# A change to a kernel

A Trainium2 kernel in raw Bass. Each change is traced through the code before it is run; then its result is given, and at the end why.

## The inputs

From the reference program:

~~~python
kernel_name = 'mk_gnn_resnorm_d2_gnn_r8_3a8b81'
~~~

The reference program's inputs, by name, type and shape:

~~~text
x: float32 [1250, 512]
src: int32 [21250]
dst: int32 [21250]
edge_attr_20: float32 [21250, 20]
edge_attr_3: float32 [21250, 3]
edge_weight: float32 [21250]
L0_gnn_Ws_self: float32 [3, 512, 512]
L0_gnn_Ws_neigh: float32 [3, 512, 512]
L0_gnn_bs: float32 [3, 512]
L1_gnn_W_in2f_s: float32 [128, 128]
L1_gnn_W_in2f_v: float32 [128, 128]
L1_gnn_Wf1: float32 [20, 128]
L1_gnn_bf1: float32 [128]
L1_gnn_Wf2: float32 [128, 768]
L1_gnn_bf2: float32 [768]
L1_gnn_W1_s: float32 [256, 128]
L1_gnn_W1_v: float32 [256, 128]
L1_gnn_W2_s: float32 [128, 128]
L1_gnn_W2_v: float32 [128, 128]
~~~

## The kernel

This version passes the check below. Parts that the changes do not touch are left out, as marked.

~~~python
from contextlib import ExitStack
import concourse.bass as bass
from concourse import mybir
F32 = mybir.dt.float32
F32R = mybir.dt.float32r
BF16 = mybir.dt.bfloat16
I32 = mybir.dt.int32
I16 = mybir.dt.int16
ALU = mybir.AluOpType
ACT = mybir.ActivationFunctionType
AX = mybir.AxisListType
P = 128
LN_EPS = 1e-5
PI = 3.141592653589793
Y0 = (1.0 / (4.0 * PI)) ** 0.5
Y1 = (3.0 / (4.0 * PI)) ** 0.5
REC = 32
C_ONE, C_CUT, C_DIR, C_DST, C_OWN = 20, 21, 22, 25, 26
NF = C_ONE + 1
M_SCALED, M_SA, M_SB, M_VA, M_ALL = 0, 1, 2, 3, 6
N_SUMS = 8
def plan(n_nodes, n_edges):
    nb = -(-n_nodes // P)
    gt = 4
    gsz = gt * P
    groups = (n_edges + nb * (gsz - 1)) // gsz
    groups += 1 - groups % 2
    ep = max(k for k in range(1, P + 1) if n_edges % k == 0)
    return nb, gt, gsz, groups, ep, n_edges // ep
def over_groups(engine, groups, body):
    body(0, 0)
    body(1, 1)
    with engine.Fori(0, (groups - 5) // 2, 1) as i:
        body(2 * i + 2, 0)
        body(2 * i + 3, 1)
    body(groups - 3, 0)
    body(groups - 2, 1)
    body(groups - 1, 0)
def gnn_resnorm(nc, x, src, dst, edge_f, edge_r, edge_w, ws_self, ws_neigh, bs,
                w_in_s, w_in_v, wf1, bf1, w_f2, bf2, w1_s, w1_v, w2_s, w2_v, out):
    N, D = x.shape
    E = src.shape[0]
    LAYERS = ws_self.shape[0]
    C = w_in_s.shape[0]
    K = D // P
    NB, GT, GSZ, G, EP, ET = plan(N, E)
    T = G * GT
    NP = NB * P
    TAIL = N - (NB - 1) * P
    SH = GSZ.bit_length() - 1
    SLICES = [(s, min(s + 512, NP)) for s in range(0, NP, 512)]
    ST = 5
    assert C == P and D == 4 * P and ET % (2 * ST) == 0 and GSZ == 1 << SH and LAYERS == 3
    slots = nc.dram_tensor("edge_slots", (P * T, REC), F32, kind="Internal").ap()
    table = nc.dram_tensor("node_rows", (NP, D), F32, kind="Internal").ap()
    with ExitStack() as ctx:
        def sb(name, shape, dt=F32):
            return ctx.enter_context(nc.sbuf_tensor(name, shape, dt))
        def sem(name):
            return ctx.enter_context(nc.semaphore(name))
        def at(offset, name, shape, dt=F32):
            return nc.alloc_sbuf_tensor_at(name, shape, dt, offset=offset)
        ps = ctx.enter_context(nc.psum_tensor("ps", [P, 8, 512], F32))
        psf = ps[:, :, :].rearrange("p b n -> p (b n)")
        bias = sb("bias", [P, D])
        WIN = sb("WIN", [P, 2, P])
        WF1 = sb("WF1", [P, P], F32R)
        wf1_raw = sb("wf1_raw", [P, P])
        x_in = sb("x_in", [P, 4, D])
        tmp = sb("tmp", [P, 2, 2, D])
# ... lines 71 to 99 left out
        R_AT = -(-nc.sbuf_base // 64) * 64
        R_HT = R_AT + 4 * NB * NP
        R_G = R_HT + 8 * K * NP
        R_WS = R_G + 8 * NB * D
        R_WN = R_WS + 8 * K * D
        R_RAW = R_WN + 8 * K * D
        assert R_RAW + 4 * K * D + 4 * ET <= nc.sbuf_usable_end, (R_RAW + 4 * K * D + 4 * ET, nc.sbuf_usable_end)
        AT = at(R_AT, "AT", [P, NB * NP])
        AT_r = at(R_AT, "AT_r", [P, NB, NP], F32R)
        AT_rounded = AT_r[:, :, :].rearrange("p j n -> p (j n)")
        HT = at(R_HT, "HT", [P, 2, K, NP], F32R)
        GN = at(R_G, "GN", [P, 2, NB, D], F32R)
        Ws = at(R_WS, "Ws", [P, 2, K, D], F32R)
        Wn = at(R_WN, "Wn", [P, 2, K, D], F32R)
        raw = at(R_RAW, "raw", [P, K, D])
# ... lines 115 to 135 left out
        place_lo = ht[:, 13 * ET:14 * ET].bitcast(I32)
        place_hi = ht[:, 14 * ET:15 * ET].bitcast(I32)
        norm = ht[:, 15 * ET:18 * ET]
        SHARE = T // 2
        share = at(R_WS, "share", [P, SHARE * REC])
        oh_dst = at(R_WN, "oh_dst", [P, 4, NP], BF16)
        oh_own = at(R_WN + 8 * NP, "oh_own", [P, 4, P], BF16)
        DH = 5
        deg_hots = at(R_WN, "deg_hots", [EP, DH, NP], BF16)
        degrees = tmp[0:1, :, :, :].rearrange("p a b d -> p (a b d)")[:, 0:NP]
        NC = 1024
        counts_sb = x_in[:, :, :].rearrange("p u n -> p (u n)")
        X = at(R_WN, "X", [P, NB, D])
        XT = at(R_HT + 4 * K * NP, "XT", [P, K, NP])
        TAB = at(R_AT + 4 * K * NP, "TAB", [P, K, NP])
        NA = N_SUMS * P
        agg = at(R_AT, "agg", [P, NB * NA])
        o = R_AT + 4 * NB * NA
        WF = at(o, "WF", [P, 2, 4, P], F32R)
# ... lines 155 to 194 left out
        s = {name: sem(name) for name in (
            "edges_loaded", "x_loaded_0", "x_loaded_1", "x_loaded_2", "x_loaded_3", "weights_loaded",
            "edge_weights_loaded", "raw_loaded", "bias_loaded", "w_hi", "w_split", "pads_written",
            "consts_made", "zeroed", "sort_step", "counts_ready", "blocks_known", "totals_ready", "edge_copied", "norm_sq",
            "norm_ready", "staged", "scattered_0", "scattered_1", "rec_loaded", "rec_split",
            "one_hots", "tile_summed", "block_added", "counts_copied", "counts_added", "deg_hots", "deg_summed", "deg_copied", "deg_ready", "inv_ready",
            "max_ready", "max_turned", "many_ready", "h_turned", "ht_hi", "ht_done", "g_ready", "g_hi",
            "g_done", "dense_ready", "dense_step", "h_ready", "z_ready", "x_turned", "xt_copied", "var_ready", "std_ready", "x1_ready", "table_ready", "table_copied",
            "table_written", "prep", "staged_f", "f_turned", "ft_copied", "hid_ready",
            "hid_abs", "hid_exp", "hid_ln", "hid_done", "w_ready", "msg_ready", "dot_step", "dot_begun", "act_turns", "hid_full", "hid_hi", "vb_hi", "vb_lo", "rec_hi",
            "va_ready", "edges_summed", "agg_added", "agg_zeroed", "filter_prep", "idx_copied",
# ... lines 206 to 208 left out
        block = ctx.enter_context(nc.Block())
        def atleast(eng, semaphore, value):
            if not isinstance(value, int) or value > 0:
                eng.wait_ge(semaphore, value)
        class Chain:
            def __init__(self, eng, semaphore):
                self.eng, self.semaphore, self.n = eng, semaphore, 0
            def __call__(self, instruction):
                instruction.then_inc(self.semaphore, 1)
                self.n += 1
                self.eng.wait_ge(self.semaphore, self.n)
        PREPARED = 11
        SORTED = 24
        HALVES = ET // ST
        @block.sync
        def _(sp):
# ... lines 225 to 228 left out
            sp.dma_start(f_raw, edge_f.rearrange("(p t) c -> p (t c)", p=EP)).then_inc(s["edges_loaded"], 16)
            sp.dma_start(raw[:, :, :], ws_neigh[0, :, :].rearrange("(k p) n -> p k n", p=P)).then_inc(s["raw_loaded"], 16)
            def load_x(b, load):
                n = P if b < NB - 1 else TAIL
                sp.dma_start(x_in[0:n, load % 4, :], x[b * P:b * P + n, :]).then_inc(s[f"x_loaded_{load % 4}"], 16)
            for b in range(4):
                load_x(b, b)
# ... lines 236 to 238 left out
            for i in range(4):
                sp.dma_start(slot_rows[:, i * n:(i + 1) * n], pads[:, :]).then_inc(s["pads_written"], 16)
            sp.wait_ge(s["zeroed"], 3)
            for buf, w in ((WIN[:, 0, :], w_in_s), (WIN[:, 1, :], w_in_v), *((wf1_raw[q:q + NF - 1, :], wf1) for q in range(0, P, 32)),
                           *((wf1_raw[q + NF - 1:q + NF, :], bf1.rearrange("(a f) -> a f", a=1))
                             for q in range(0, P, 32))):
                sp.dma_start(buf, w).then_inc(s["weights_loaded"], 16)
            sp.dma_start(bias[:, :], bs[0:1, :].to_broadcast([P, D])).then_inc(s["bias_loaded"], 16)
            for b in range(4, NB):
                sp.wait_ge(s["h_turned"], b - 3)
                load_x(b, b)
            sp.wait_ge(s["w_split"], 1)
            sp.dma_start(raw[:, :, :], ws_self[0, :, :].rearrange("(k p) n -> p k n", p=P)).then_inc(s["raw_loaded"], 16)
            sp.wait_ge(s["scattered_0"], 16 * ST * (HALVES // 2))
            sp.wait_ge(s["scattered_1"], 16 * ST * (HALVES // 2))
            for i in range(2):
                sp.wait_ge(s["rec_split"], 2 * i)
                sp.dma_start(share[:, :], slot_rows[:, i * SHARE * REC:(i + 1) * SHARE * REC]).then_inc(s["rec_loaded"], 16)
            with sp.Fori(0, LAYERS - 1, 1) as i:
                for u, w in ((0, ws_neigh), (1, ws_self)):
                    sp.wait_ge(s["w_split"], 2 * i + 2 + u)
                    sp.dma_start(raw[:, :, :], w[bass.ds(i + 1, 1), :, :].rearrange("a (k p) n -> p (a k) n", p=P)
                                 ).then_inc(s["raw_loaded"], 16)
                sp.wait_ge(s["dense_step"], 2 * NB * i + 2 * NB)
                sp.dma_start(bias[:, :], bs[bass.ds(i + 1, 1), :].to_broadcast([P, D])).then_inc(s["bias_loaded"], 16)
            for b in range(4):
                load_x(b, NB + b)
            for b in range(4, NB):
                sp.wait_ge(s["z_ready"], b - 3)
                load_x(b, NB + b)
            sp.wait_ge(s["dense_ready"], LAYERS * NB)
            for buf, w in ((rec[:, :], slot_rows), (wf2_raw[:, :], w_f2),
                           (W1[:, 0, :, :], w1_s.rearrange("(f u) c -> f u c", u=2)),
                           (W1[:, 1, :, :], w1_v.rearrange("(f u) c -> f u c", u=2)),
                           (W2[:, 0, :], w2_s), (W2[:, 1, :], w2_v)):
                sp.dma_start(buf, w).then_inc(s["edge_weights_loaded"], 16)
            sp.wait_ge(s["z_ready"], NB)
            sp.dma_start(bf_raw, bf2[0:4 * P].rearrange("(a f) -> a f", a=1).to_broadcast([3, 4 * P])
                         ).then_inc(s["edge_weights_loaded"], 16)
# ... lines 278 to 287 left out
        def _(pool):
# ... lines 289 to 305 left out
            with pool.Fori(0, HALVES // 2, 1) as i:
                for h in range(2):
                    pool.wait_ge(s["staged"], 4 * i + 2 * h + 2)
                    pool.sem_inc(s["turns"], 1)
                    for k in range(ST):
# ... lines 311 to 316 left out
            def add_counts(g, h, counts):
                pool.wait_ge(s["counts_copied"], g + 1)
                atleast(pool, s["counts_added"], g)
                pool.sem_inc(s["turns"], 1)
                b = nc.gpsimd.value_load(group_block[0:1, bass.ds(g, 1)], min_val=0, max_val=NB - 1)
                a = counts[:, bass.ds(b * NP, NC)]
                pool.tensor_tensor(a, a.bitcast(F32), counts_sb[:, h * NC:(h + 1) * NC], ALU.add).then_inc(s["counts_added"], 1)
            too_many = nc.gpsimd.value_load(many[0:1, 0:1], min_val=0, max_val=1)
            with pool.If(too_many):
                over_groups(pool, G, lambda g, h: add_counts(g, h, AT))
            with pool.Else():
                over_groups(pool, G, lambda g, h: add_counts(g, h, AT_rounded))
            pool.wait_ge(s["rec_split"], 5)
            def copy_index(g, h):
                atleast(pool, s["msg_ready"], 16 * (g - 1))
                pool.tensor_copy(gather_idx[:, h, :], dst_idx[:, bass.ds(g * GT, GT)]).then_inc(s["idx_copied"], 1)
                pool.wait_ge(s["idx_copied"], g + 1)
                pool.sem_inc(s["turns"], 1)
            def gather(h, k):
                pool.indirect_dma_start(
                    out=rows[:, h, k, :], out_offset=None, in_=table[:, :],
                    in_offset=bass.IndirectOffsetOnAxis(ap=gather_idx[:, h, k:k + 1], axis=0),
                ).then_inc(gathered[h][k], 16)
# ... lines 340 to 356 left out
            def split_features(g):
                pool.tensor_tensor(rec_f[:, :, 2:4, 0:NF],
                                   rec[:, bass.ds(g * GT * REC, GT * REC)].rearrange("p (k u c) -> p k u c", u=1, c=REC)
                                   [:, :, :, 0:NF].to_broadcast([P, GT, 2, NF]),
                                   rec_hi[:, :, :].rearrange("p k (u c) -> p k u c", u=1).bitcast(F32)
                                   .to_broadcast([P, GT, 2, NF]), ALU.subtract).then_inc(s["staged_f"], 1)
            def split_hidden(g, h):
                pool.wait_ge(s["hid_hi"], g + 1)
                pool.tensor_tensor(hid[:, h, 1, :], h_full, hid[:, h, 0, :].bitcast(F32), ALU.subtract
                                   ).then_inc(s["hid_done"], 1)
# ... lines 367 to 380 left out
        def _(act):
            act.preload_act_table_set("natural_log_exp_and_others")
            er = E_rec.rearrange("p (t c) -> p t c", c=REC)
            act.wait_ge(s["edges_loaded"], 80)
            act.activation(er[:, :, C_DST], dst_i, ACT.Copy).then_inc(s["edge_copied"], 1)
            act.activation(er[:, :, C_CUT], w_raw, ACT.Copy).then_inc(s["edge_copied"], 1)
            act.activation(er[:, :, 0:20], f_raw.rearrange("p (t c) -> p t c", c=20), ACT.Copy).then_inc(s["edge_copied"], 1)
            act.wait_ge(s["norm_sq"], 1)
            act.activation(norm[:, 0:ET], norm[:, ET:2 * ET], ACT.Sqrt).then_inc(s["norm_ready"], 1)
            act.preload_act_table_set("natural_log_exp_and_others")
            def w_hi(w, n):
                act.wait_ge(s["raw_loaded"], 16 * (n + 1))
                act.activation(w[:, 0, :, :], raw[:, :, :], ACT.Copy).then_inc(s["w_hi"], 1)
            def ht_hi(b, done):
                act.wait_ge(s["h_turned"], done + 1)
                act.activation(HT[:, 0, :, b * P:(b + 1) * P], ps[:, b % 2, :].rearrange("p (k n) -> p k n", k=K),
                               ACT.Copy).then_inc(s["ht_hi"], 1)
            def g_hi(b, done):
                act.wait_ge(s["g_ready"], done + 1)
                act.activation(GN[:, 0, b, :], ps[:, 2 + b % 2, :], ACT.Copy).then_inc(s["g_hi"], 1)
            w_hi(Wn, 0)
            act.wait_ge(s["sort_step"], SORTED)
            for b in range(NB):
                ht_hi(b, b)
                g_hi(b, b)
            act.wait_ge(s["deg_summed"], ET)
            act.activation(degrees, psf[0:1, 2048:2048 + NP], ACT.Copy).then_inc(s["deg_copied"], 1)
            def copy_counts(g, h):
                act.wait_ge(s["tile_summed"], GT * (g + 1))
                atleast(act, s["counts_added"], g - 1)
                act.activation(counts_sb[:, h * NC:(h + 1) * NC], psf[:, 1536 * h:1536 * h + NC], ACT.Copy
                               ).then_inc(s["counts_copied"], 1)
            act.wait_ge(s["rec_split"], 5)
            w_hi(Ws, 1)
            over_groups(act, G, copy_counts)
            act.wait_ge(s["tile_summed"], T)
            with act.Fori(0, LAYERS - 1, 1) as i:
                w_hi(Wn, 2 * i + 2)
                for b in range(NB):
                    act.wait_ge(s["dense_step"], 2 * NB * i + 2 * b + 2)
                    act.activation(tmp[:, b % 2, 0, :], tmp[:, b % 2, 1, :], ACT.Relu).then_inc(s["h_ready"], 1)
                    if b >= 1:
                        ht_hi(b - 1, NB * i + NB + b - 1)
                ht_hi(NB - 1, NB * i + 2 * NB - 1)
                w_hi(Ws, 2 * i + 3)
                for b in range(NB):
                    g_hi(b, NB * i + NB + b)
            act.wait_ge(s["var_ready"], 1)
            act.activation(rstd[:, 1, :], rstd[:, 0, :], ACT.Sqrt).then_inc(s["std_ready"], 1)
            act.preload_act_table_set("natural_log_exp_and_others")
            def stage_features(g):
                atleast(act, s["f_turned"], g)
                atleast(act, s["staged_f"], g)
                act.activation(rec_hi[:, :, :],
                               rec[:, bass.ds(g * GT * REC, GT * REC)].rearrange("p (k c) -> p k c", c=REC)[:, :, 0:NF],
                               ACT.Copy).then_inc(s["rec_hi"], 1)
                act.wait_ge(s["rec_hi"], 2 * g + 1)
                act.activation(rec_f[:, :, 0:2, 0:NF], rec_hi[:, :, :].rearrange("p k (u c) -> p k u c", u=1)
                               .bitcast(F32).to_broadcast([P, GT, 2, NF]), ACT.Copy).then_inc(s["rec_hi"], 1)
# ... lines 440 to 453 left out
            def copy_features(g):
                act.wait_ge(s["f_turned"], g + 1)
                atleast(act, s["hid_ready"], g)
                act.activation(f_t, ps[:, 0, :], ACT.Copy).then_inc(s["ft_copied"], 1)
            def hid_1(g):
                act.wait_ge(s["hid_ready"], g + 1)
                act.activation(h_abs, ps[:, 1, :].rearrange("p (u f) -> p u f", f=P), ACT.Abs).then_inc(s["hid_abs"], 1)
                act.wait_ge(s["hid_abs"], g + 1)
                act.activation(h_exp.rearrange("p (u f) -> p u f", f=P), h_abs, ACT.Exp, scale=-1.0).then_inc(s["hid_exp"], 1)
            def hid_2(g):
                act.wait_ge(s["hid_exp"], g + 1)
                act.activation(h_ln, h_exp, ACT.Ln, bias=half[:, :], scale=0.5).then_inc(s["hid_ln"], 1)
            def hid_hi(g, h):
                act.wait_ge(s["hid_full"], g + 1)
                atleast(act, s["w_ready"], GT * (g - 1))
                act.activation(hid[:, h, 0, :], h_full, ACT.Copy).then_inc(s["hid_hi"], 1)
            def gathered_all(g, h):
                return 16 * (g // 2 + 1) if isinstance(g, int) else 8 * g + (16 if h == 0 else 8)
            def begin_dot(g, h, k):
                n = g * GT + k
                act.wait_ge(gathered[h][k], gathered_all(g, h))
                act.sem_inc(s["act_turns"], 1)
                act.activation(dots[:, k, 0, :], rows[:, h, k, P:2 * P], ACT.Copy,
                               scale=rec[:, bass.ds(n * REC + C_DIR, 1)]).then_inc(s["dot_begun"], 1)
            def direct(g, h, k):
                n = g * GT + k
                act.wait_ge(s["msg_ready"], 4 * n + 2)
                act.activation(vb_hi[:, k, :, :], vb[:, k, :, :], ACT.Copy).then_inc(s["vb_hi"], 1)
                for i in range(3):
                    act.activation(msg[:, k, M_VA + i, :], msg[:, k, M_SCALED, :], ACT.Copy,
                                   scale=rec[:, bass.ds(n * REC + C_DIR + i, 1)]).then_inc(s["va_ready"], 1)
# ... lines 485 to 516 left out
            def copy_agg(b):
                act.wait_ge(s["agg_turned"], b + 1)
                if b >= 2:
                    act.wait_ge(s["s_ready"], b - 1)
                for u in range(2):
                    act.activation(agg_t[:, b % 2, 4 * u:4 * u + 4, :],
                                   ps[:, u, :].rearrange("p (m n) -> p m n", m=4), ACT.Copy).then_inc(s["agg_copied"], 1)
# ... lines 524 to 542 left out
        def _(dve):
# ... lines 544 to 603 left out
            assert step.n == SORTED
            def w_lo(w, n):
                dve.wait_ge(s["w_hi"], n + 1)
                v.tensor_tensor(w[:, 1, :, :], raw[:, :, :], w[:, 0, :, :].bitcast(F32), ALU.subtract).then_inc(s["w_split"], 1)
            def ht_lo(b, u, done):
                dve.wait_ge(s["ht_hi"], done + 1)
                v.tensor_tensor(HT[:, 1, :, bass.ds(b * P, P)], ps[:, u, :].rearrange("p (k n) -> p k n", k=K),
                                HT[:, 0, :, bass.ds(b * P, P)].bitcast(F32), ALU.subtract).then_inc(s["ht_done"], 1)
            def g_lo(b, u, done):
                dve.wait_ge(s["g_hi"], done + 1)
                v.tensor_tensor(GN[:, 1, bass.ds(b, 1), :], ps[:, 2 + u:3 + u, :],
                                GN[:, 0, bass.ds(b, 1), :].bitcast(F32), ALU.subtract).then_inc(s["g_done"], 1)
            def stage_edges(i, h):
                atleast(dve, s[f"scattered_{h}"], 16 * ST * i)
                v.tensor_copy(stage[:, h, :, :].rearrange("p k c -> p (k c)"),
                              E_rec[:, bass.ds((i * 2 + h) * (ST * REC), ST * REC)]).then_inc(s["staged"], 1)
                v.tensor_copy(stage_idx[:, h, :], row_i[:, bass.ds((i * 2 + h) * ST, ST)]).then_inc(s["staged"], 1)
            stage_edges(0, 0)
            stage_edges(0, 1)
            w_lo(Wn, 0)
            with v.Fori(0, NB // 2, 1) as i:
                for h in range(2):
                    stage_edges(i + 1, h)
                    ht_lo(2 * i + h, h, 2 * i + h)
                    g_lo(2 * i + h, h, 2 * i + h)
            dve.wait_ge(s["g_ready"], NB)
            dve.wait_ge(s["consts_made"], 9)
            left = HALVES // 2 - NB // 2 - 1
            PER = ET // left // DH * DH
            def degree_hots(t, k):
                atleast(dve, s["deg_summed"], t - DH + 1)
                v.tensor_scalar(deg_hots[:, k % DH, :], iota_n[0:EP, :], E_rec[:, bass.ds(t * REC + C_DST, 1)], None,
                                ALU.is_equal).then_inc(s["deg_hots"], 1)
# ... lines 637 to 645 left out
            for k in range(left * PER, ET):
                degree_hots(k, k)
            dve.wait_ge(s["deg_ready"], 1)
            step(v.tensor_scalar(small[:, 8, :], ps[:, 7, 0:NB], 1.0, None, ALU.max))
            v.reciprocal(inv_deg[:, :], small[:, 8, :]).then_inc(s["inv_ready"], 1)
# ... lines 651 to 660 left out
            step(v.scalar_tensor_tensor(out=pair_block[:, 0:G - 1], in0=group_block[:, 1:G], scalar=16.0,
                                        in1=group_block[:, 0:G - 1], op0=ALU.mult, op1=ALU.add))
            dve.wait_ge(s["scattered_0"], 16 * ST * (HALVES // 2))
            dve.wait_ge(s["scattered_1"], 16 * ST * (HALVES // 2))
            dve.wait_ge(s["many_ready"], 1)
            too_many = v.value_load(many[0:1, 0:1], min_val=0, max_val=1)
            with v.If(too_many):
                v.memset(AT[:, :], 0.0).then_inc(s["prep"], 1)
            with v.Else():
                v.memset(AT_rounded.bitcast(F32), 0.0).then_inc(s["prep"], 1)
            sh = share[:, :].rearrange("p (t c) -> p t c", c=REC)
            for i in range(2):
                dve.wait_ge(s["rec_loaded"], 16 * (i + 1))
                v.tensor_copy(dst_f[:, i * SHARE:(i + 1) * SHARE], sh[:, :, C_DST]).then_inc(s["rec_split"], 1)
                v.tensor_copy(own_f[:, i * SHARE:(i + 1) * SHARE], sh[:, :, C_OWN]).then_inc(s["rec_split"], 1)
            dve.wait_ge(s["rec_split"], 4)
            v.tensor_copy(dst_idx[:, :], dst_f[:, :]).then_inc(s["rec_split"], 1)
            dve.wait_ge(s["prep"], 1)
            w_lo(Ws, 1)
            dve.wait_ge(s["g_ready"], NB)
            def one_hots(g):
                for k in range(GT):
                    t = g * GT + k
                    atleast(dve, s["tile_summed"], t - 3)
                    v.tensor_scalar(oh_dst[:, k % 4, :], iota_n[:, :], dst_f[:, bass.ds(t, 1)], None,
                                    ALU.is_equal).then_inc(s["one_hots"], 1)
                    v.tensor_scalar(oh_own[:, k % 4, :], iota_n[:, 0:P], own_f[:, bass.ds(t, 1)], None,
                                    ALU.is_equal).then_inc(s["one_hots"], 1)
            def add_block(g, h, counts):
                dve.wait_ge(s["tile_summed"], GT * (g + 1))
                atleast(dve, s["block_added"], g)
                b = v.value_load(group_block[0:1, bass.ds(g, 1)], min_val=0, max_val=NB - 1)
                a = counts[:, bass.ds(b * NP + NC, NP - NC)]
                v.tensor_tensor(a, a.bitcast(F32), psf[:, 1536 * h + NC:1536 * h + NP], ALU.add).then_inc(s["block_added"], 1)
            def count_group(g, h, counts):
                one_hots(g)
                if not (isinstance(g, int) and g == 0):
                    add_block(g - 1, 1 - h, counts)
# ... lines 699 to 702 left out
                over_groups(v, G, lambda g, h: count_group(g, h, AT_rounded))
                add_block(G - 1, (G - 1) % 2, AT_rounded)
            dve.wait_ge(s["inv_ready"], 1)
            def combine(l, b):
                dve.wait_ge(s["bias_loaded"], 16 * l + 16)
                dve.wait_ge(s["dense_ready"], l * NB + b + 1)
                pd = 4 + 2 * (b % 2)
                v.scalar_tensor_tensor(out=tmp[:, b % 2, 0, :], in0=ps[:, pd + 1, :], scalar=inv_deg[:, b:b + 1],
                                       in1=bias[:, :], op0=ALU.mult, op1=ALU.add).then_inc(s["dense_step"], 1)
                dve.wait_ge(s["dense_step"], l * (2 * NB) + 2 * b + 1)
                v.tensor_tensor(tmp[:, b % 2, 1, :], tmp[:, b % 2, 0, :], ps[:, pd, :], ALU.add).then_inc(s["dense_step"], 1)
            dve.wait_ge(s["weights_loaded"], 160)
            c = C ** -0.5
            v.tensor_scalar(WIN[:, :, :], WIN[:, :, :], c, None, ALU.mult).then_inc(s["prep"], 1)
            with v.Fori(0, LAYERS - 1, 1) as i:
                w_lo(Wn, 2 * i + 2)
                for b in range(NB):
                    dve.wait_ge(s["h_turned"], NB * i + NB + b - 1 if b >= 2 else NB * i + NB)
                    combine(i, b)
                    if b >= 1:
# ... lines 723 to 725 left out
                for b in range(NB):
                    g_lo(b, b % 2, NB * i + NB + b)
            dve.wait_ge(s["h_turned"], NB * LAYERS)
            for b in range(NB):
                combine(LAYERS - 1, b)
                dve.wait_ge(s["dense_step"], 2 * NB * (LAYERS - 1) + 2 * b + 2)
                load = NB + b
                dve.wait_ge(s[f"x_loaded_{load % 4}"], 16 * (load // 4 + 1))
                v.tensor_tensor(X[:, b, :], x_in[:, load % 4, :], tmp[:, b % 2, 1, :], ALU.add).then_inc(s["z_ready"], 1)
                dve.wait_ge(s["z_ready"], b + 1)
                step(v.bn_stats(stats[:, b, :], X[:, b, :]))
                step(v.bn_aggr(mv[:, b, :], stats[:, b, :]))
            v.tensor_scalar(rstd[:, 0, :], mv[:, :, 1], LN_EPS, None, ALU.add).then_inc(s["var_ready"], 1)
            dve.wait_ge(s["std_ready"], 1)
            step(v.reciprocal(rstd[:, 2, :], rstd[:, 1, :]))
# ... lines 741 to 774 left out
            def finish_hidden(g):
                dve.wait_ge(s["hid_ln"], g + 1)
                atleast(dve, s["hid_hi"], g)
                atleast(dve, s["hid_done"], g)
                v.scalar_tensor_tensor(out=h_full, in0=ps[:, 1, :], scalar=0.0, in1=h_ln,
                                       op0=ALU.max, op1=ALU.add).then_inc(s["hid_full"], 1)
# ... lines 781 to 813 left out
            def add_sums(g, h):
                dve.wait_ge(s["edges_summed"], GT * (g + 1))
                atleast(dve, s["agg_added"], g)
                if isinstance(g, int):
                    b = v.value_load(group_block[0:1, g:g + 1], min_val=0, max_val=NB - 1)
                elif h == 1:
                    two["blocks"] = v.value_load(pair_block[0:1, bass.ds(g, 1)], min_val=0, max_val=17 * (NB - 1))
                    b = (two["blocks"] & 15).with_bounds(min_val=0, max_val=NB - 1)
                else:
                    b = (two["blocks"] >> 4).with_bounds(min_val=0, max_val=NB - 1)
                a = agg[:, bass.ds(b * NA, NA)]
                v.tensor_tensor(a, a, psf[:, (4 + 2 * h) * 512:(6 + 2 * h) * 512], ALU.add).then_inc(s["agg_added"], 1)
            def edge_group(g, h):
                is_first = isinstance(g, int) and g == 0
                is_last = isinstance(g, int) and g == G - 1
                messages(g, h, 0)
                messages(g, h, 1)
                if not is_last:
                    finish_hidden(g + 1)
                messages(g, h, 2)
                if not is_first:
                    add_sums(g - 1, 1 - h)
                messages(g, h, 3)
            over_groups(v, G, edge_group)
            add_sums(G - 1, (G - 1) % 2)
            def softplus(b):
                dve.wait_ge(s["s_step"], 3 * b + 3)
                dve.wait_ge(s["v_copied"], b + 1)
                if b >= 2:
                    dve.wait_ge(s["o_ready"], b - 1)
                v.scalar_tensor_tensor(out=sv[:, b % 2, 0, :], in0=ps[:, 2 + b % 2, 0:P], scalar=0.0,
                                       in1=s_tmp[:, b % 2, 2, :], op0=ALU.max, op1=ALU.add).then_inc(s["sv_ready"], 1)
            def residual(b):
                dve.wait_ge(s["o_ready"], b + 1)
                po = ps[:, 4 + b % 2, :]
                n = b * 4
                v.tensor_tensor(X[:, b, 0:P], X[:, b, 0:P], po[:, 0:P], ALU.add).then_inc(s["z_step"], 1)
                xv = X[:, b, P:].rearrange("p (f i) -> p i f", i=3)
                v.tensor_tensor(xv, xv, po[:, P:].rearrange("p (i f) -> p i f", i=3), ALU.add).then_inc(s["z_step"], 1)
                dve.wait_ge(s["z_step"], n + 2)
                v.bn_stats(stats[:, b, :], X[:, b, :]).then_inc(s["z_step"], 1)
                dve.wait_ge(s["z_step"], n + 3)
                v.bn_aggr(mv[:, b, :], stats[:, b, :]).then_inc(s["z_step"], 1)
# ... lines 857 to 862 left out
            v.tensor_scalar(rstd[:, 0, :], mv[:, :, 1], LN_EPS, None, ALU.add).then_inc(s["var_ready"], 1)
# ... lines 864 to 869 left out
        def _(pe):
# ... lines 871 to 875 left out
            mm(ps[0:EP, 7, 0:NB], lower[0:EP, 0:EP], counts, start=True, stop=True)
            mm(ps[:, 7, 16:16 + NB], ones[0:EP, :], counts, start=True, stop=True).then_inc(s["totals_ready"], 1)
            def turn(source, b, ready):
                for f, a in enumerate(source):
                    last = nc.tensor.transpose(ps[:, b % 2, f * P:(f + 1) * P], a, ident[:, :])
                last.then_inc(s[ready], 1)
            split = ((0, 0), (0, 1), (1, 0))
            def rows_times(bank, b, w):
                for j, (x_part, w_part) in enumerate(split):
                    for f in range(K):
                        last = mm(ps[:, bank, :], HT[:, x_part, f, b * P:(b + 1) * P], w[:, w_part, f, :],
                                  start=(j == 0 and f == 0), stop=(j == 2 and f == K - 1))
                return last
            def times_neighbours(b, done):
                pe.wait_ge(s["ht_done"], done + 1)
                atleast(pe, s["g_done"], done - 1)
                rows_times(2 + b % 2, b, Wn).then_inc(s["g_ready"], 1)
            pe.wait_ge(s["w_split"], 1)
            for b in range(NB + 1):
                if b < NB:
                    pe.wait_ge(s[f"x_loaded_{b % 4}"], 16 * (b // 4 + 1))
                    atleast(pe, s["ht_done"], b - 1)
                    turn([x_in[:, b % 4, f * P:(f + 1) * P] for f in range(K)], b, "h_turned")
                if b >= 1:
                    times_neighbours(b - 1, b - 1)
            def sum_degrees(t, k, first, last):
                pe.wait_ge(s["deg_hots"], t + 1)
                for a, z in SLICES:
                    done = mm(psf[0:1, 2048 + a:2048 + z], ones_bf[0:EP, 0:1], deg_hots[:, k, a:z], start=first, stop=last)
                done.then_inc(s["deg_summed"], 1)
            for k in range(DH):
                sum_degrees(k, k, k == 0, False)
            with pe.Fori(1, ET // DH - 1, 1) as i:
                for k in range(DH):
# ... lines 910 to 913 left out
            for b in range(NB):
                last = mm(ps[:, 7, b:b + 1], degrees[:, b * P:(b + 1) * P], ones[0:1, 0:1], start=True, stop=True)
            last.then_inc(s["deg_ready"], 1)
            pe.wait_ge(s["max_ready"], 1)
            nc.tensor.transpose(ps[0:1, 6, 0:P], small[:, 9, 0:1], ident[:, :]).then_inc(s["max_turned"], 1)
            pe.wait_ge(s["g_done"], NB)
            def count_group(g, h):
                atleast(pe, s["block_added"], g - 1)
                atleast(pe, s["counts_copied"], g - 1)
                for k in range(GT):
                    pe.wait_ge(s["one_hots"], 2 * GT * g + 2 * k + 2)
                    for a, z in SLICES:
                        last = mm(psf[:, 1536 * h + a:1536 * h + z], oh_own[:, k % 4, :], oh_dst[:, k % 4, a:z],
                                  start=(k == 0), stop=(k == GT - 1))
                    last.then_inc(s["tile_summed"], 1)
            over_groups(pe, G, count_group)
            pe.wait_ge(s["many_ready"], 1)
            pe.wait_ge(s["block_added"], G)
            pe.wait_ge(s["counts_added"], G)
            too_many = nc.tensor.value_load(many[0:1, 0:1], min_val=0, max_val=1)
            a_t = AT[:, :].rearrange("p (j n) -> p j n", j=NB)
            def mean_block(bank, b):
                with nc.tensor.If(too_many):
                    for part in range(2):
                        for j in range(NB):
                            mm(ps[:, bank, :], a_t[:, j, b * P:(b + 1) * P], GN[:, part, j, :].bitcast(F32),
                               start=(part == 0 and j == 0), stop=(part == 1 and j == NB - 1))
                with nc.tensor.Else():
                    for part in range(2):
                        for j in range(NB):
                            mm(ps[:, bank, :], AT_r[:, j, b * P:(b + 1) * P], GN[:, part, j, :],
                               start=(part == 0 and j == 0), stop=(part == 1 and j == NB - 1))
            def dense_block(l, b):
                pe.wait_ge(s["dense_step"], l * (2 * NB) + (2 * b - 2 if b >= 2 else 0))
                mean_block(5 + 2 * (b % 2), b)
                rows_times(4 + 2 * (b % 2), b, Ws).then_inc(s["dense_ready"], 1)
            pe.wait_ge(s["w_split"], 2)
            with pe.Fori(0, LAYERS - 1, 1) as i:
                def turn_relu(b):
                    pe.wait_ge(s["h_ready"], NB * i + b + 1)
                    pe.wait_ge(s["ht_done"], NB * i + NB + b - 1)
                    turn([tmp[:, b % 2, 0, f * P:(f + 1) * P] for f in range(K)], b, "h_turned")
                pe.wait_ge(s["g_done"], NB * i + NB)
                pe.wait_ge(s["w_split"], 2 * i + 2)
                for b in range(NB):
                    dense_block(i, b)
                    if b >= 1:
                        turn_relu(b - 1)
                turn_relu(NB - 1)
                pe.wait_ge(s["w_split"], 2 * i + 3)
                for b in range(NB):
                    times_neighbours(b, NB * i + NB + b)
            pe.wait_ge(s["g_done"], NB * LAYERS)
            pe.wait_ge(s["w_split"], 2 * LAYERS)
            for b in range(NB):
                dense_block(LAYERS - 1, b)
# ... lines 970 to 983 left out
            def turn_features(g):
                pe.wait_ge(s["rec_hi"], 2 * g + 2)
                pe.wait_ge(s["staged_f"], g + 1)
                atleast(pe, s["ft_copied"], g)
                for k in range(GT):
                    last = nc.tensor.transpose(ps[:, 0, k * P:(k + 1) * P],
                                               rec_f[:, k, :, :].rearrange("p u c -> p (u c)"), ident[:, :])
                last.then_inc(s["f_turned"], 1)
            def hidden(g):
                pe.wait_ge(s["ft_copied"], g + 1)
                atleast(pe, s["hid_full"], g)
                mm(ps[:, 1, :], WF1[:, :], f_t, start=True, stop=True).then_inc(s["hid_ready"], 1)
            def weights(g, h, k):
                if k == 0:
                    pe.wait_ge(s["hid_done"], g + 1)
                mm(ps[:, 2 + k % 2, :], ones3[:, :], bf3[:, :], start=True, stop=False)
                for j, (h_part, w_part) in enumerate(split):
                    last = mm(ps[:, 2 + k % 2, :], hid[:, h, h_part, k * P:(k + 1) * P], WF[:, w_part, :, :],
                              start=False, stop=(j == 2))
                last.then_inc(s["w_ready"], 1)
# ... lines 1004 to 1047 left out
            def turn_agg(b):
                if b >= 1:
                    pe.wait_ge(s["agg_copied"], 2 * b)
                for m in range(8):
                    last = nc.tensor.transpose(ps[:, m // 4, (m % 4) * P:(m % 4 + 1) * P], ag[:, b, m, :], ident[:, :])
                last.then_inc(s["agg_turned"], 1)
            def mix(b):
                pe.wait_ge(s["agg_copied"], 2 * b + 2)
                if b >= 2:
                    pe.wait_ge(s["sv_ready"], b - 1)
                a = agg_t[:, b % 2, :, :]
                pb = ps[:, 2 + b % 2, :]
                mm(pb[:, 0:P], W1[:, 0, 0, :], a[:, 0, :], start=True, stop=False)
                mm(pb[:, 0:P], W1[:, 0, 1, :], a[:, 1, :], start=False, stop=True)
                mm(pb[:, P:], W1[:, 1, 0, :], a[:, 2:5, :], start=True, stop=False)
                mm(pb[:, P:], W1[:, 1, 1, :], a[:, 5:8, :], start=False, stop=True).then_inc(s["s_ready"], 1)
            def project(b):
                pe.wait_ge(s["sv_ready"], b + 1)
                if b >= 2:
                    pe.wait_ge(s["z_step"], 4 * (b - 1))
                for m in range(4):
                    last = mm(ps[:, 4 + b % 2, m * P:(m + 1) * P], sv[:, b % 2, m, :], W2[:, min(m, 1), :],
                              start=True, stop=True)
                last.then_inc(s["o_ready"], 1)
# ... lines 1072 to 1079 left out
INS = ("x", "src", "dst", "edge_attr_20", "edge_attr_3", "edge_weight",
# ... lines 1081 to 1083 left out
def kernel(**inputs):
# ... lines 1085 to 1089 left out
    for name in INS:
        a = np.ascontiguousarray(inputs[name])
        arrays[f"in_{name}"] = a
        args.append(nc.dram_tensor(f"in_{name}", a.shape, mybir.dt.from_np(a.dtype), kind="ExternalInput").ap())
    shape = inputs["x"].shape
    out = nc.dram_tensor("out", shape, F32, kind="ExternalOutput").ap()
# ... lines 1096 to 1099 left out
~~~

## The check

Each version is built for the chip and then run in the instruction-level simulator with its race detector on. The run must end, and the outputs must be finite and agree with the reference within bounds. A version can fail by a data race, a semaphore race, a deadlock, NaN or inf, wrong values, a read of memory that it has not written, or a refusal by the build. The simulator fills memory that was never written with NaN and refuses most reads of bytes that still belong to an earlier tile.

## Change 1, to the kernel above

~~~diff
--- before.py
+++ after.py
@@ -108,6 +108,7 @@
         AT_r = at(R_AT, "AT_r", [P, NB, NP], F32R)
         AT_rounded = AT_r[:, :, :].rearrange("p j n -> p (j n)")
         HT = at(R_HT, "HT", [P, 2, K, NP], F32R)
+        S0 = at(R_HT + 4 * K * NP, "S0", [P, K, NP])
         GN = at(R_G, "GN", [P, 2, NB, D], F32R)
         Ws = at(R_WS, "Ws", [P, 2, K, D], F32R)
         Wn = at(R_WN, "Wn", [P, 2, K, D], F32R)
@@ -136,8 +137,9 @@
         place_lo = ht[:, 13 * ET:14 * ET].bitcast(I32)
         place_hi = ht[:, 14 * ET:15 * ET].bitcast(I32)
         norm = ht[:, 15 * ET:18 * ET]
-        SHARE = T // 2
-        share = at(R_WS, "share", [P, SHARE * REC])
+        SHARE = T // 4
+        shares = (x_in[:, :, :].rearrange("p u n -> p (u n)")[:, 0:SHARE * REC],
+                  tmp[:, :, :, :].rearrange("p a b n -> p (a b n)")[:, 0:SHARE * REC])
         oh_dst = at(R_WN, "oh_dst", [P, 4, NP], BF16)
         oh_own = at(R_WN + 8 * NP, "oh_own", [P, 4, P], BF16)
         DH = 5
@@ -196,10 +198,10 @@
             "edges_loaded", "x_loaded_0", "x_loaded_1", "x_loaded_2", "x_loaded_3", "weights_loaded",
             "edge_weights_loaded", "raw_loaded", "bias_loaded", "w_hi", "w_split", "pads_written",
             "consts_made", "zeroed", "sort_step", "counts_ready", "blocks_known", "totals_ready", "edge_copied", "norm_sq",
-            "norm_ready", "staged", "scattered_0", "scattered_1", "rec_loaded", "rec_split",
+            "norm_ready", "staged", "scattered_0", "scattered_1", "rec_loaded_0", "rec_loaded_1", "rec_split",
             "one_hots", "tile_summed", "block_added", "counts_copied", "counts_added", "deg_hots", "deg_summed", "deg_copied", "deg_ready", "inv_ready",
             "max_ready", "max_turned", "many_ready", "h_turned", "ht_hi", "ht_done", "g_ready", "g_hi",
-            "g_done", "dense_ready", "dense_step", "h_ready", "z_ready", "x_turned", "xt_copied", "var_ready", "std_ready", "x1_ready", "table_ready", "table_copied",
+            "g_done", "own_ready", "own_copied", "dense_ready", "mean_ready", "dense_step", "h_ready", "z_ready", "x_turned", "xt_copied", "var_ready", "std_ready", "x1_ready", "table_ready", "table_copied",
             "table_written", "prep", "staged_f", "f_turned", "ft_copied", "hid_ready",
             "hid_abs", "hid_exp", "hid_ln", "hid_done", "w_ready", "msg_ready", "dot_step", "dot_begun", "act_turns", "hid_full", "hid_hi", "vb_hi", "vb_lo", "rec_hi",
             "va_ready", "edges_summed", "agg_added", "agg_zeroed", "filter_prep", "idx_copied",
@@ -244,16 +246,19 @@
                              for q in range(0, P, 32))):
                 sp.dma_start(buf, w).then_inc(s["weights_loaded"], 16)
             sp.dma_start(bias[:, :], bs[0:1, :].to_broadcast([P, D])).then_inc(s["bias_loaded"], 16)
+            sp.wait_ge(s["w_split"], 1)
+            sp.dma_start(raw[:, :, :], ws_self[0, :, :].rearrange("(k p) n -> p k n", p=P)).then_inc(s["raw_loaded"], 16)
             for b in range(4, NB):
                 sp.wait_ge(s["h_turned"], b - 3)
                 load_x(b, b)
-            sp.wait_ge(s["w_split"], 1)
-            sp.dma_start(raw[:, :, :], ws_self[0, :, :].rearrange("(k p) n -> p k n", p=P)).then_inc(s["raw_loaded"], 16)
             sp.wait_ge(s["scattered_0"], 16 * ST * (HALVES // 2))
             sp.wait_ge(s["scattered_1"], 16 * ST * (HALVES // 2))
-            for i in range(2):
-                sp.wait_ge(s["rec_split"], 2 * i)
-                sp.dma_start(share[:, :], slot_rows[:, i * SHARE * REC:(i + 1) * SHARE * REC]).then_inc(s["rec_loaded"], 16)
+            sp.wait_ge(s["h_turned"], NB)
+            sp.wait_ge(s["deg_ready"], 1)
+            for i in range(4):
+                if i >= 2:
+                    sp.wait_ge(s["rec_split"], 2 * (i - 1))
+                sp.dma_start(shares[i % 2], slot_rows[:, i * SHARE * REC:(i + 1) * SHARE * REC]).then_inc(s[f"rec_loaded_{i % 2}"], 16)
             with sp.Fori(0, LAYERS - 1, 1) as i:
                 for u, w in ((0, ws_neigh), (1, ws_self)):
                     sp.wait_ge(s["w_split"], 2 * i + 2 + u)
@@ -326,7 +331,7 @@
                 over_groups(pool, G, lambda g, h: add_counts(g, h, AT))
             with pool.Else():
                 over_groups(pool, G, lambda g, h: add_counts(g, h, AT_rounded))
-            pool.wait_ge(s["rec_split"], 5)
+            pool.wait_ge(s["rec_split"], 9)
             def copy_index(g, h):
                 atleast(pool, s["msg_ready"], 16 * (g - 1))
                 pool.tensor_copy(gather_idx[:, h, :], dst_idx[:, bass.ds(g * GT, GT)]).then_inc(s["idx_copied"], 1)
@@ -400,9 +405,20 @@
                 act.activation(GN[:, 0, b, :], ps[:, 2 + b % 2, :], ACT.Copy).then_inc(s["g_hi"], 1)
             w_hi(Wn, 0)
             act.wait_ge(s["sort_step"], SORTED)
+            def copy_own(b):
+                act.wait_ge(s["own_ready"], b + 1)
+                act.activation(S0[:, :, b * P:(b + 1) * P], ps[:, 4 + b % 2, :].rearrange("p (k n) -> p k n", k=K),
+                               ACT.Copy).then_inc(s["own_copied"], 1)
             for b in range(NB):
                 ht_hi(b, b)
                 g_hi(b, b)
+                if b == 1:
+                    act.wait_ge(s["pads_written"], 64)
+                    w_hi(Ws, 1)
+                if b >= 2:
+                    copy_own(b - 2)
+            copy_own(NB - 2)
+            copy_own(NB - 1)
             act.wait_ge(s["deg_summed"], ET)
             act.activation(degrees, psf[0:1, 2048:2048 + NP], ACT.Copy).then_inc(s["deg_copied"], 1)
             def copy_counts(g, h):
@@ -410,8 +426,7 @@
                 atleast(act, s["counts_added"], g - 1)
                 act.activation(counts_sb[:, h * NC:(h + 1) * NC], psf[:, 1536 * h:1536 * h + NC], ACT.Copy
                                ).then_inc(s["counts_copied"], 1)
-            act.wait_ge(s["rec_split"], 5)
-            w_hi(Ws, 1)
+            act.wait_ge(s["rec_split"], 9)
             over_groups(act, G, copy_counts)
             act.wait_ge(s["tile_summed"], T)
             with act.Fori(0, LAYERS - 1, 1) as i:
@@ -621,11 +636,15 @@
             stage_edges(0, 0)
             stage_edges(0, 1)
             w_lo(Wn, 0)
-            with v.Fori(0, NB // 2, 1) as i:
+            def split_blocks(i):
                 for h in range(2):
                     stage_edges(i + 1, h)
                     ht_lo(2 * i + h, h, 2 * i + h)
                     g_lo(2 * i + h, h, 2 * i + h)
+            split_blocks(0)
+            w_lo(Ws, 1)
+            with v.Fori(1, NB // 2, 1) as i:
+                split_blocks(i)
             dve.wait_ge(s["g_ready"], NB)
             dve.wait_ge(s["consts_made"], 9)
             left = HALVES // 2 - NB // 2 - 1
@@ -668,15 +687,14 @@
                 v.memset(AT[:, :], 0.0).then_inc(s["prep"], 1)
             with v.Else():
                 v.memset(AT_rounded.bitcast(F32), 0.0).then_inc(s["prep"], 1)
-            sh = share[:, :].rearrange("p (t c) -> p t c", c=REC)
-            for i in range(2):
-                dve.wait_ge(s["rec_loaded"], 16 * (i + 1))
+            for i in range(4):
+                sh = shares[i % 2].rearrange("p (t c) -> p t c", c=REC)
+                dve.wait_ge(s[f"rec_loaded_{i % 2}"], 16 * (i // 2 + 1))
                 v.tensor_copy(dst_f[:, i * SHARE:(i + 1) * SHARE], sh[:, :, C_DST]).then_inc(s["rec_split"], 1)
                 v.tensor_copy(own_f[:, i * SHARE:(i + 1) * SHARE], sh[:, :, C_OWN]).then_inc(s["rec_split"], 1)
-            dve.wait_ge(s["rec_split"], 4)
+            dve.wait_ge(s["rec_split"], 8)
             v.tensor_copy(dst_idx[:, :], dst_f[:, :]).then_inc(s["rec_split"], 1)
             dve.wait_ge(s["prep"], 1)
-            w_lo(Ws, 1)
             dve.wait_ge(s["g_ready"], NB)
             def one_hots(g):
                 for k in range(GT):
@@ -703,6 +721,7 @@
                 over_groups(v, G, lambda g, h: count_group(g, h, AT_rounded))
                 add_block(G - 1, (G - 1) % 2, AT_rounded)
             dve.wait_ge(s["inv_ready"], 1)
+            dve.wait_ge(s["own_copied"], NB)
             def combine(l, b):
                 dve.wait_ge(s["bias_loaded"], 16 * l + 16)
                 dve.wait_ge(s["dense_ready"], l * NB + b + 1)
@@ -710,11 +729,14 @@
                 v.scalar_tensor_tensor(out=tmp[:, b % 2, 0, :], in0=ps[:, pd + 1, :], scalar=inv_deg[:, b:b + 1],
                                        in1=bias[:, :], op0=ALU.mult, op1=ALU.add).then_inc(s["dense_step"], 1)
                 dve.wait_ge(s["dense_step"], l * (2 * NB) + 2 * b + 1)
-                v.tensor_tensor(tmp[:, b % 2, 1, :], tmp[:, b % 2, 0, :], ps[:, pd, :], ALU.add).then_inc(s["dense_step"], 1)
+                blocks = lambda a: a.rearrange("p (k n) -> p k n", k=K)
+                own = S0[:, :, b * P:(b + 1) * P] if isinstance(l, int) and l == 0 else blocks(ps[:, pd, :])
+                v.tensor_tensor(blocks(tmp[:, b % 2, 1, :]), blocks(tmp[:, b % 2, 0, :]), own, ALU.add
+                                ).then_inc(s["dense_step"], 1)
             dve.wait_ge(s["weights_loaded"], 160)
             c = C ** -0.5
             v.tensor_scalar(WIN[:, :, :], WIN[:, :, :], c, None, ALU.mult).then_inc(s["prep"], 1)
-            with v.Fori(0, LAYERS - 1, 1) as i:
+            for i in range(LAYERS - 1):
                 w_lo(Wn, 2 * i + 2)
                 for b in range(NB):
                     dve.wait_ge(s["h_turned"], NB * i + NB + b - 1 if b >= 2 else NB * i + NB)
@@ -890,6 +912,10 @@
                 pe.wait_ge(s["ht_done"], done + 1)
                 atleast(pe, s["g_done"], done - 1)
                 rows_times(2 + b % 2, b, Wn).then_inc(s["g_ready"], 1)
+            def times_own(b):
+                pe.wait_ge(s["w_split"], 2)
+                atleast(pe, s["own_copied"], b - 1)
+                rows_times(4 + b % 2, b, Ws).then_inc(s["own_ready"], 1)
             pe.wait_ge(s["w_split"], 1)
             for b in range(NB + 1):
                 if b < NB:
@@ -898,11 +924,16 @@
                     turn([x_in[:, b % 4, f * P:(f + 1) * P] for f in range(K)], b, "h_turned")
                 if b >= 1:
                     times_neighbours(b - 1, b - 1)
+                if b >= 3:
+                    times_own(b - 3)
+            times_own(NB - 2)
+            times_own(NB - 1)
             def sum_degrees(t, k, first, last):
                 pe.wait_ge(s["deg_hots"], t + 1)
                 for a, z in SLICES:
                     done = mm(psf[0:1, 2048 + a:2048 + z], ones_bf[0:EP, 0:1], deg_hots[:, k, a:z], start=first, stop=last)
                 done.then_inc(s["deg_summed"], 1)
+            pe.wait_ge(s["own_copied"], NB)
             for k in range(DH):
                 sum_degrees(k, k, k == 0, False)
             with pe.Fori(1, ET // DH - 1, 1) as i:
@@ -932,23 +963,28 @@
             pe.wait_ge(s["counts_added"], G)
             too_many = nc.tensor.value_load(many[0:1, 0:1], min_val=0, max_val=1)
             a_t = AT[:, :].rearrange("p (j n) -> p j n", j=NB)
-            def mean_block(bank, b):
+            def mean_block(bank, b, ready):
                 with nc.tensor.If(too_many):
                     for part in range(2):
                         for j in range(NB):
-                            mm(ps[:, bank, :], a_t[:, j, b * P:(b + 1) * P], GN[:, part, j, :].bitcast(F32),
-                               start=(part == 0 and j == 0), stop=(part == 1 and j == NB - 1))
+                            last = mm(ps[:, bank, :], a_t[:, j, b * P:(b + 1) * P], GN[:, part, j, :].bitcast(F32),
+                                      start=(part == 0 and j == 0), stop=(part == 1 and j == NB - 1))
+                    last.then_inc(s[ready], 1)
                 with nc.tensor.Else():
                     for part in range(2):
                         for j in range(NB):
-                            mm(ps[:, bank, :], AT_r[:, j, b * P:(b + 1) * P], GN[:, part, j, :],
-                               start=(part == 0 and j == 0), stop=(part == 1 and j == NB - 1))
+                            last = mm(ps[:, bank, :], AT_r[:, j, b * P:(b + 1) * P], GN[:, part, j, :],
+                                      start=(part == 0 and j == 0), stop=(part == 1 and j == NB - 1))
+                    last.then_inc(s[ready], 1)
             def dense_block(l, b):
-                pe.wait_ge(s["dense_step"], l * (2 * NB) + (2 * b - 2 if b >= 2 else 0))
-                mean_block(5 + 2 * (b % 2), b)
-                rows_times(4 + 2 * (b % 2), b, Ws).then_inc(s["dense_ready"], 1)
+                atleast(pe, s["dense_step"], l * (2 * NB) + (2 * b - 2 if b >= 2 else 0))
+                if l == 0:
+                    mean_block(5 + 2 * (b % 2), b, "dense_ready")
+                else:
+                    mean_block(5 + 2 * (b % 2), b, "mean_ready")
+                    rows_times(4 + 2 * (b % 2), b, Ws).then_inc(s["dense_ready"], 1)
             pe.wait_ge(s["w_split"], 2)
-            with pe.Fori(0, LAYERS - 1, 1) as i:
+            for i in range(LAYERS - 1):
                 def turn_relu(b):
                     pe.wait_ge(s["h_ready"], NB * i + b + 1)
                     pe.wait_ge(s["ht_done"], NB * i + NB + b - 1)
~~~

### Trace

1. Hunks in order.
- `S0` is a new F32 view at `R_HT + 4*K*NP`.
- `share` in `R_WS` becomes two `shares`, in `x_in` and `tmp`, with `SHARE = T // 4`.
- New semaphores: `rec_loaded_0/1`, `own_ready`, `own_copied`, `mean_ready`.
- SP: the `ws_self[0]` load moves before the later x loads. Record loads wait for `h_turned` NB and `deg_ready`, in four trips.
- Pool: the threshold 5 becomes 9.
- ACT: `copy_own` from banks 4 and 5, and `w_hi(Ws, 1)` moves to b == 1.
- DVE: the first `split_blocks` is peeled, `w_lo(Ws, 1)` moves, four record trips, `combine` reads `S0` in layer 0, and the layer loop is unrolled.
- PE: `times_own`, a wait before `sum_degrees`, increments inside the If branches, layer 0 without the Ws product, and the layer loop unrolled.

2. Does `S0` destroy live data? `HT` is `[P, 2, K, NP]` of four bytes, so its part 1 starts at `R_HT + 4*K*NP` and spans 4*K*NP bytes. `S0` is exactly `HT[:, 1]`, and `S0[:, :, b*P:(b+1)*P]` is the lo part of block b. Its readers are `times_neighbours(b)` and `times_own(b)`. In PE program order the first comes at trip b+1 and the second at trip b+3 or in the tail. `copy_own(b)` waits for `own_ready` b+1, set by the last matmul of `times_own(b)`. The Trainium skill's TensorE page states that matmuls start and end in program order, so both readers have finished. While block b is overwritten, PE may read b+1, whose columns are disjoint.

3. Who overwrites `S0` before `combine(0, b)` reads it? The next writer is the layer-0 `ht_lo` of the same block. It needs `ht_hi` of that block, which needs `h_turned`, then `h_ready`, then `dense_step` 2b+2. That last value comes from the add that reads `S0`. The call line is in the left-out lines 723 to 725, but the chain runs through waits in the helpers. ACT's `S0` writes precede DVE's reads by `dve.wait_ge(s["own_copied"], NB)`.

4. Own-product handshake, with NB = 10 as an example.
- PE trip 3: `turn(3)`, neighbours 2, `times_own(0)`, which needs `w_split` 2. Trip 4 runs own 1, trip 5 runs own 2 with `own_copied` ≥ 1, trip 10 runs own 7, and the tail runs 8 and 9.
- ACT b = 2 does `ht_hi(2)`, `g_hi(2)`, `copy_own(0)`. `g_hi(2)` needs `g_ready` 3, set by PE at trip 3 before own 0.
- ACT b = 3 needs `h_turned` 4, set at trip 3 before own 0, and `g_ready` 4 from trip 4. That trip needs `ht_done` 4, from DVE.
- The last: `times_own(9)` needs `own_copied` 8, set by `copy_own(7)`, which needs `own_ready` 8, already issued.

Each block appears once on either side, and no cycle forms.

5. Could the early Ws load jam the start? SP waits for `w_split` 1, made by DVE's `w_lo(Wn, 0)` before any turn; PE's turns wait for the same value. ACT performs `w_hi(Ws, 1)` after `g_hi(1)`, which needs `g_ready` 2 from PE trip 2. That trip needs `ht_done` 2, from DVE's `split_blocks(0)`. DVE reaches `w_lo(Ws, 1)` afterwards, and needs only `w_hi` 2. `raw_loaded` 32 depends on the SP load, issued before SP waits for any new turn. PE trip 3 finds `w_split` 2 in turn. The queue orders agree.

6. Raw reuse: `raw` gets `ws_self[0]` after `w_split` 1, when both readers of the old data are done. `ws_neigh[1]` follows `w_split` 2 in SP's loop, so load numbers 0, 1, 2 match the n arguments.

7. Who else owns `R_WS` that early? The removed `share` was its printed user; `deg_hots` and `oh_dst` start at `R_WN`. ACT's new wait for `pads_written` 64 guards the pad source. Lines 115 to 135, where other scratch is placed, are left out, so whether edge records lie there cannot be closed from them. The sort itself has ended by `sort_step` SORTED.

8. Do the new shares fit? `x_in` and `tmp` each hold 2048 floats per partition. `SHARE*REC` is 32G floats, 128G bytes against 8192, so G ≤ 64 is needed. The old share took 256G bytes against 16384 in `R_WS`, the same bound. T = 4G, so four trips cover T exactly.

9. Share lifetimes. `x_in` is free once `h_turned` reaches NB, since PE's last transpose of it sets that value. `tmp` row 0 holds `degrees`, read by the matmuls whose last one sets `deg_ready`. Load 2 waits for `rec_split` 2, and load 3 for `rec_split` 4, after both readers of the buffer. Each semaphore has one DMA in flight: load 2 on `rec_loaded_0` is issued after DVE has passed value 16. DVE waits 16, 16, 32, 32. ACT's counts into `x_in` wait for `rec_split` 9, which follows all eight copies plus `dst_idx`. `combine` writes `tmp` on DVE after its wait for 8.

10. Does the new `deg_ready` wait on SP close a cycle? `deg_ready` needs the degree hots, PE and ACT's `deg_copied`. All the x loads and the scatter waits lie earlier on SP. DVE waits for records only after `deg_ready` and the memset. It is open.

11. PSUM banks: own uses 4 and 5, with neighbours on 2 and 3, turns on 0 and 1, and totals on 7. `times_own(b)` waits for `own_copied` b-1, so the bank's former block, b-2, has been read. `sum_degrees` uses floats from 2048, banks 4 up; the new wait for `own_copied` NB precedes it. The Trainium skill's PSUM page demands separation by bank and quadrant, and these waits give it. `degree_hots` overwrites Wn only after `g_ready` NB; own uses Ws.

12. Layer 0 dense: `mean_block(5 + 2*(b % 2), b, "dense_ready")` increments once in whichever branch is taken. `combine` reads bank pd+1 and `S0`, so bank pd is not needed. Reuse of the mean bank at b ≥ 2 waits for `dense_step` 2b-2, the end of `combine(b-2)`. `mean_ready` has no waiter, so its value cannot block. At layers 1 and 2 the last own matmul sets `dense_ready` after the mean.

13. Layout: `S0[p, k, b*P+n]` holds bank column k*128+n of node row p. `blocks(tmp)` gives the same k, n split, so the add matches element by element. One PSUM input at most enters the add, and ACT writes F32 to SBUF. All are legal.

14. Unrolling: `i` is an integer in `combine`, so `l == 0` selects `S0` only in the first trip. In PE, i = 0 waits for `w_split` 2 then 3, and i = 1 waits for 4 then 5, matching the order Wn, Ws, Wn, Ws. ACT and SP keep their hardware loops with the same values. Ws for layer 1 is written by ACT after all the layer-0 turns, long after `times_own`.

15. Forecast: no fault follows from the printed lines. The riskiest access is `copy_own` writing over `HT[:, 1]`, closed by `act.wait_ge(s["own_ready"], b + 1)` on its near side and the `dense_step` chain on its far side. The remaining doubt is scratch placed in `R_WS` by unprinted lines. A pass is expected.

Verdict before the run: it passes the check (chance of passing: 83 in 100).

### Result

The version passed the check.

## Why change 1 passed

A near version failed with a semaphore race:

~~~text
SemaphoreRace: DVE (I-2495) waits for semaphore $124 rec_loaded >= 16, which can be met by SP (I-141) (incremented it to 16) and also by SP (I-142) (incremented it to 32): on hardware the wait may pass after either.
~~~

From that version to this one (the hunks that bear on the fault; one other is left out):

~~~diff
--- before.py
+++ after.py
@@ -199,8 +199,8 @@
             "edge_weights_loaded", "raw_loaded", "bias_loaded", "w_hi", "w_split", "pads_written",
             "consts_made", "zeroed", "sort_step", "counts_ready", "blocks_known", "totals_ready", "edge_copied", "norm_sq",
-            "norm_ready", "staged", "scattered_0", "scattered_1", "rec_loaded", "rec_split",
+            "norm_ready", "staged", "scattered_0", "scattered_1", "rec_loaded_0", "rec_loaded_1", "rec_split",
             "one_hots", "tile_summed", "block_added", "counts_copied", "counts_added", "deg_hots", "deg_summed", "deg_copied", "deg_ready", "inv_ready",
             "max_ready", "max_turned", "many_ready", "h_turned", "ht_hi", "ht_done", "g_ready", "g_hi",
-            "g_done", "own_ready", "own_copied", "dense_ready", "dense_step", "h_ready", "z_ready", "x_turned", "xt_copied", "var_ready", "std_ready", "x1_ready", "table_ready", "table_copied",
+            "g_done", "own_ready", "own_copied", "dense_ready", "mean_ready", "dense_step", "h_ready", "z_ready", "x_turned", "xt_copied", "var_ready", "std_ready", "x1_ready", "table_ready", "table_copied",
             "table_written", "prep", "staged_f", "f_turned", "ft_copied", "hid_ready",
             "hid_abs", "hid_exp", "hid_ln", "hid_done", "w_ready", "msg_ready", "dot_step", "dot_begun", "act_turns", "hid_full", "hid_hi", "vb_hi", "vb_lo", "rec_hi",
@@ -259,5 +259,5 @@
                 if i >= 2:
                     sp.wait_ge(s["rec_split"], 2 * (i - 1))
-                sp.dma_start(shares[i % 2], slot_rows[:, i * SHARE * REC:(i + 1) * SHARE * REC]).then_inc(s["rec_loaded"], 16)
+                sp.dma_start(shares[i % 2], slot_rows[:, i * SHARE * REC:(i + 1) * SHARE * REC]).then_inc(s[f"rec_loaded_{i % 2}"], 16)
             with sp.Fori(0, LAYERS - 1, 1) as i:
                 for u, w in ((0, ws_neigh), (1, ws_self)):
@@ -690,5 +690,5 @@
             for i in range(4):
                 sh = shares[i % 2].rearrange("p (t c) -> p t c", c=REC)
-                dve.wait_ge(s["rec_loaded"], 16 * (i + 1))
+                dve.wait_ge(s[f"rec_loaded_{i % 2}"], 16 * (i // 2 + 1))
                 v.tensor_copy(dst_f[:, i * SHARE:(i + 1) * SHARE], sh[:, :, C_DST]).then_inc(s["rec_split"], 1)
                 v.tensor_copy(own_f[:, i * SHARE:(i + 1) * SHARE], sh[:, :, C_OWN]).then_inc(s["rec_split"], 1)
~~~

The change keeps two record loads in flight. For i = 0 and i = 1 the SP loop has no wait between its two `dma_start` calls, since `if i >= 2:` skips it. The line that keeps this right is `.then_inc(s[f"rec_loaded_{i % 2}"], 16)`, paired on DVE with `16 * (i // 2 + 1)`.

The near version put both loads on one `rec_loaded`. The message says that DVE (I-2495), waiting for 16, could be served by SP (I-141) or SP (I-142). The Trainium skill's DMA page gives the same rule: up to 16 engines post separately, so two DMAs that share a semaphore can fill a count before the first one's data has landed. On a chip DVE could then copy `dst_f` from a half-filled share (not run).

With two semaphores, load 2 raises `rec_loaded_0` again only after `rec_split` reaches 2, which DVE's copies produce after its wait for 16. Load 3 likewise follows `rec_split` 4. The kernel before the change could use one semaphore, because `sp.wait_ge(s["rec_split"], 2 * i)` held its second load back until both copies of the first were done.

The trace in hindsight. The forecast was right. Step 9 decided it: "Each semaphore has one DMA in flight", with waits of 16, 16, 32, 32, which recount correctly. Step 15 named `copy_own` as the riskiest access, while the near run broke at the record loads.

Step 14 is false in "matching the order Wn, Ws, Wn, Ws": PE's waits for `w_split` 2, 3, 4, 5 meet the splits of Ws, Wn, Ws, Wn, as `w_lo(Wn, 0)` is number 1. The wait values themselves are right. Step 10 is too broad in "All the x loads": SP issues the second set, `load_x(b, NB + b)`, after its `deg_ready` wait. `deg_ready` needs none of them, so its conclusion stands.

Step 7 rested on left-out lines, and its claim that the `pads_written` wait "guards the pad source" was a guess. The pass shows that no conflict in `R_WS` was detected, but does not confirm where the pads lie.

To carry over. When one staging buffer becomes two and a second DMA may start before the first is consumed, check for each wait on a load semaphore that every increment it does not count is ordered after that wait or after the increments it counts; two loads in flight on one semaphore break this when a wait counts only the first.
